# A change to a kernel

A Trainium2 kernel in Tile for eight cores. Each change is traced through the code before it is run; then its result is given, and at the end why.

## The inputs

From the reference program:

~~~python
kernel_name = 'mk_seq_postln_d1_jaxref_r8_8279a6'
~~~

The reference program's inputs, by name, type and shape, before any split over the cores:

~~~text
L0_attn_hidden_states: bfloat16 [8, 512, 256]
L0_attn_Wq: bfloat16 [256, 256]
L0_attn_Wk: bfloat16 [256, 256]
L0_attn_Wv: bfloat16 [256, 256]
L0_attn_Wo: bfloat16 [256, 256]
L0_attn_Wg1: bfloat16 [8, 256]
L0_attn_Wg2: bfloat16 [256, 8]
L0_attn_o_norm_weight: bfloat16 [8]
L0_ffn_shared_w1: bfloat16 [2, 256, 176]
L0_ffn_shared_b1: bfloat16 [2, 176]
L0_ffn_shared_w2: bfloat16 [2, 176, 256]
L0_ffn_shared_b2: bfloat16 [2, 256]
L0_ffn_routed_w1: bfloat16 [16, 256, 176]
L0_ffn_routed_b1: bfloat16 [16, 176]
L0_ffn_routed_w2: bfloat16 [16, 176, 256]
L0_ffn_routed_b2: bfloat16 [16, 256]
L0_ffn_centroids: bfloat16 [16, 256]
L0_ffn_bias: bfloat16 [16]
~~~

## The kernel

This version passes the check below. Lines that stand in the diff are not repeated here, as marked.

~~~python
import numpy as np
import concourse.bass as bass
import concourse.tile as tile
from concourse import mybir
F32 = mybir.dt.float32
BF = mybir.dt.bfloat16
ALU = mybir.AluOpType
ACTF = mybir.ActivationFunctionType
AX = mybir.AxisListType
PSUM = bass.MemoryType.PSUM
P = 128
NT = 4
H = 32
BIG = 1.0e30
SCALE = float(1.0 / np.sqrt(8.0))
def input_shard_spec():
    return {"L0_attn_hidden_states": (("core_a", "core_b", "hbm"), None, None)}
def _const_table():
    p = np.arange(P)
    cols = {}
    parts = []
    at = 0
    def add(name, a):
        nonlocal at
        a = np.asarray(a, np.float32).reshape(P, -1)
        cols[name] = (at, at + a.shape[1])
        at += a.shape[1]
        parts.append(a)
    inv = 1.0 / 10000.0 ** (np.arange(0, 8, 2, dtype=np.float32) / 8.0)
    rot = np.zeros((P, NT, 16), np.float32)
    for j in range(NT):
        ang = (j * P + p).astype(np.float32)[:, None] * inv[None, :].astype(np.float32)
        rot[:, j, 0:4] = rot[:, j, 4:8] = np.cos(ang)
# ... lines 34 to 40 stand in the diff
    for j in range(NT):
        for n in range(16):
            kc[:, j, n] = np.where(4 * j + p // 32 == n, -BIG, 0.0)
        kc[:, j, 16] = 1.0
    add("kc", kc)
    q = np.arange(P)
    add("qsel", np.where((p[:, None] < 4) & (q[None, :] // 32 == p[:, None]), 1.0, 0.0))
    gm = np.zeros((P, NT, 16), np.float32)
    for j in range(NT):
        for r in range(4):
            gm[r, j, 4 * j + r + 1:] = -BIG
            gm[r, j, 4 * j + r] = BIG
    add("gm", gm)
    add("exp8", np.where((p[:, None] < 16) & (q[None, :] // 8 == p[:, None]), 0.125, 0.0))
    add("ones2", np.where(p[:, None] < 2, 1.0, 0.0) * np.ones((1, P)))
    return np.concatenate(parts, 1), cols
def bc(ap, shape):
    return ap.to_broadcast(shape)
def kernel(tc, ins, outs):
    nc = tc.nc
    pe, dve, act, pool = nc.tensor, nc.vector, nc.scalar, nc.gpsimd
    def full(h):
        return h[tuple(slice(None) for _ in h.shape)]
    A = lambda n: full(ins["L0_attn_" + n])
    M = lambda n: full(ins["L0_ffn_" + n])
    x_d = A("hidden_states")
    out_d = outs[0]
    table, cols = _const_table()
    table_d = nc.inline_tensor(table)
# ... lines 70 to 93 stand in the diff
        with nc.allow_non_contiguous_dma(reason="352 biases"):
# ... lines 95 to 220 stand in the diff
            t2 = wp.tile([P, 64, 2, 4], F32, name="rt2")
            b4 = bq[:].rearrange("p (h d) -> p h d", d=8)
            b5 = bq[:].rearrange("p (h t d) -> p h t d", t=2, d=4)
# ... lines 224 to 260 stand in the diff
                          skip_group_check=True)
# ... lines 262 to 352 stand in the diff
            act.activation(e[:], b[:], ACTF.Exp, scale=-1.0)
            dve.tensor_scalar(e[:], e[:], 1.0, None, ALU.add)
            sc = wp.tile([P, 16], F32, name="sc")
            dve.reciprocal(sc[:], e[:])
# ... lines 357 to 362 stand in the diff
            dve.tensor_reduce(dn[:], gt[:], axis=AX.X, op=ALU.add)
            dve.tensor_scalar(dn[:], dn[:], 1e-8, None, ALU.max)
# ... lines 365 to 407 stand in the diff
                (recv,) = cc.sems
# ... lines 409 to 436 stand in the diff
~~~

## The check

Each version is built for the chip and then run in the instruction-level simulator with its race detector on. The run must end, and the outputs must be finite and agree with the reference within bounds. A version can fail by a data race, a semaphore race, a deadlock, NaN or inf, wrong values, a read of memory that it has not written, or a refusal by the build. The simulator fills memory that was never written with NaN and refuses most reads of bytes that still belong to an earlier tile. Tile gives a tile its slot at its first write; tiles of one tag take their slots in the order in which the code first writes them, while other ready work may be reordered; a deadlock over slots is found when the kernel is built.

## Change 1, to the kernel above

~~~diff
--- before.py
+++ after.py
@@ -34,7 +34,6 @@
         rot[:, j, 8:12] = -np.sin(ang)
         rot[:, j, 12:16] = np.sin(ang)
     add("rot", rot)
-    add("ident", np.eye(P))
     add("avg", (p[:, None] // 32 == np.arange(4)[None, :]) / 32.0)
     add("hmask", (p[:, None] // 8 == np.arange(16)[None, :]))
     kc = np.zeros((P, NT, 24), np.float32)
@@ -70,24 +69,32 @@
     with tc.sbuf_pool(name="const", bufs=1) as cp, \
             tc.sbuf_pool(name="work", bufs=2) as wp, \
             tc.tile_pool(name="ps", bufs=1, space=PSUM) as pp:
+        act.preload_act_table_set("natural_log_exp_and_others")
         xin = cp.tile([P, NT, 256], BF, name="xin")
-        nc.sync.dma_start(out=xin[:], in_=x_d[0].rearrange("(j p) d -> p j d", p=P))
+        xv = x_d[0].rearrange("(j p) d -> p j d", p=P)
+        wraw = cp.tile([P, 4, 2, 256], BF, name="wraw")
         cst = cp.tile([P, table.shape[1]], F32, name="cst")
-        nc.scalar.dma_start(out=cst[:], in_=table_d[:, :])
-        wraw = cp.tile([P, 4, 2, 256], BF, name="wraw")
-        for n, w in enumerate(("Wq", "Wk", "Wv", "Wo")):
-            (nc.sync if n % 2 else nc.scalar).dma_start(
-                out=wraw[:, n], in_=A(w).rearrange("(t p) i -> p t i", p=P))
+        rot_w = cols["rot"][1]
+        def load_w(q, n, w):
+            q.dma_start(out=wraw[:, n], in_=A(w).rearrange("(t p) i -> p t i", p=P))
+        nc.sync.dma_start(out=xin[:, 0], in_=xv[:, 0])
+        load_w(nc.scalar, 0, "Wq")
+        load_w(nc.sync, 1, "Wk")
+        nc.scalar.dma_start(out=cst[:, :rot_w], in_=table_d[:, :rot_w])
+        load_w(nc.sync, 2, "Wv")
         wg1 = cp.tile([8, 256], BF, name="wg1")
-        nc.sync.dma_start(out=wg1[:], in_=A("Wg1")[:, :])
+        nc.scalar.dma_start(out=wg1[:], in_=A("Wg1")[:, :])
         wg2 = cp.tile([P, 2, 8], BF, name="wg2")
         nc.sync.dma_start(out=wg2[:], in_=A("Wg2").rearrange("(t p) r -> p t r", p=P))
+        nc.scalar.dma_start(out=cst[:, rot_w:], in_=table_d[:, rot_w:])
+        nc.sync.dma_start(out=xin[:, 1:], in_=xv[:, 1:])
+        load_w(nc.sync, 3, "Wo")
         onw8 = cp.tile([P, 8], BF, name="onw8")
-        nc.scalar.dma_start(out=onw8[:], in_=A("o_norm_weight")[None, :].to_broadcast([P, 8]))
+        nc.sync.dma_start(out=onw8[:], in_=A("o_norm_weight")[None, :].to_broadcast([P, 8]))
         rbias = cp.tile([P, 16], BF, name="rbias")
-        nc.scalar.dma_start(out=rbias[:], in_=M("bias")[None, :].to_broadcast([P, 16]))
+        nc.sync.dma_start(out=rbias[:], in_=M("bias")[None, :].to_broadcast([P, 16]))
         cen = cp.tile([16, 256], BF, name="cen")
-        nc.scalar.dma_start(out=cen[:], in_=M("centroids")[:, :])
+        nc.sync.dma_start(out=cen[:], in_=M("centroids")[:, :])
         b1r = cp.tile([P, 22], BF, name="b1r")
         nc.sync.dma_start(out=b1r[:], in_=M("routed_b1").flatten().rearrange("(p j) -> p j", p=P))
         sb1r = cp.tile([88, 4], BF, name="sb1r")
@@ -95,126 +102,151 @@
             nc.sync.dma_start(out=sb1r[:], in_=M("shared_b1").flatten().rearrange("(q p) -> p q", p=88))
         rb2 = cp.tile([P, 256], BF, name="rb2")
         sb2 = cp.tile([P, 256], BF, name="sb2")
-        pool.memset(rb2[:], 0.0)
-        pool.memset(sb2[:], 0.0)
+        dve.memset(rb2[:], 0.0)
+        dve.memset(sb2[:], 0.0)
         nc.sync.dma_start(out=rb2[0:16, :], in_=M("routed_b2")[:, :])
         nc.sync.dma_start(out=sb2[0:2, :], in_=M("shared_b2")[:, :])
         w1 = cp.tile([P, 2, 16, 176], BF, name="w1")
         w2 = cp.tile([P, 22, 256], BF, name="w2")
         w1s = cp.tile([P, 2, 2, 176], BF, name="w1s")
         w2s = cp.tile([88, 4, 256], BF, name="w2s")
-        nc.sync.dma_start(out=w1s[:], in_=M("shared_w1").rearrange("n (p t) f -> p n t f", t=2))
-        nc.sync.dma_start(out=w2s[:], in_=M("shared_w2").rearrange("n (q p) d -> p (n q) d", p=88))
-        for e in range(0, 16, 4):
-            for t in range(2):
-                nc.sync.dma_start(out=w1[:, t, e:e + 4],
-                                  in_=M("routed_w1")[e:e + 4].rearrange("e (p t) f -> p t e f", t=2)[:, t])
         w2v = M("routed_w2").rearrange("e f d -> (e f) d").rearrange("(p j) d -> p j d", p=P)
         nc.sync.dma_start(out=w2[:, 0:11], in_=w2v[:, 0:11])
         nc.sync.dma_start(out=w2[:, 11:22], in_=w2v[:, 11:22])
+        for e in range(0, 16, 4):
+            for t in range(2):
+                nc.sync.dma_start(out=w1[:, t, e:e + 4],
+                                  in_=M("routed_w1")[e:e + 4].rearrange("e (p t) f -> p t e f", t=2)[:, t])
+        nc.sync.dma_start(out=w1s[:], in_=M("shared_w1").rearrange("n (p t) f -> p n t f", t=2))
+        nc.sync.dma_start(out=w2s[:], in_=M("shared_w2").rearrange("n (q p) d -> p (n q) d", p=88))
         def C(name):
             a, b = cols[name]
             return cst[:, a:b]
-        ident = C("ident")
         rot = C("rot").rearrange("p (j c) -> p j c", j=NT)
         avg = C("avg")
         hmask = C("hmask")
+        kcv = C("kc").rearrange("p (j c) -> p j c", j=NT)
         identb = cp.tile([P, P], BF, name="identb")
-        dve.tensor_copy(identb[:], ident)
+        ident = cp.tile([P, P], F32, name="ident")
         gmb = cp.tile([P, NT, 16], BF, name="gmb")
-        pool.tensor_copy(gmb[:], C("gm").rearrange("p (j n) -> p j n", j=NT))
         qselb = cp.tile([P, P], BF, name="qselb")
-        pool.tensor_copy(qselb[:], C("qsel"))
         exp8b = cp.tile([P, P], BF, name="exp8b")
-        pool.tensor_copy(exp8b[:], C("exp8"))
         ones2b = cp.tile([P, P], BF, name="ones2b")
-        pool.tensor_copy(ones2b[:], C("ones2"))
         qaug = [cp.tile([P, H, 32], BF, name=f"qaug{j}") for j in range(NT)]
         kaug = [cp.tile([P, H, 32], BF, name=f"kaug{j}") for j in range(NT)]
         qaT = [cp.tile([P, 8, P], BF, name=f"qaT{j}") for j in range(NT)]
         kaT = [cp.tile([P, 8, P], BF, name=f"kaT{j}") for j in range(NT)]
         vaug = [cp.tile([P, H, 9], BF, name=f"vaug{j}") for j in range(NT)]
-        kcv = C("kc").rearrange("p (j c) -> p j c", j=NT)
-        for j in range(NT):
-            pool.tensor_copy(kaug[j][:, :, 8:32], bc(kcv[:, j][:, None, :], [P, H, 24]))
-            pool.memset(qaug[j][:, :, 8:32], 0.0)
-            pool.memset(vaug[j][:, :, 8:9], 1.0)
-        def ps_bank(dt=F32, shape=(P, 512), tag="mm", bufs=2):
-            return pp.tile(list(shape), dt, name="t_" + tag, tag=tag, bufs=bufs)
-        xT = cp.tile([P, 2, NT * P], BF, name="xT")
-        for t in range(2):
-            b = ps_bank(BF, (P, NT * P))
-            for j in range(NT):
-                pe.transpose(b[:, j * P:(j + 1) * P], xin[:, j, t * P:(t + 1) * P], identb[:])
-            act.copy(xT[:, t], b[:])
+        xT = cp.tile([P, 2, NT, P], BF, name="xT")
         wT = cp.tile([P, 2, 4, 256], BF, name="wT")
-        for n in range(3):
-            b = ps_bank(BF, (P, 2, 256))
-            for t in range(2):
-                for o in range(2):
-                    pe.transpose(b[:, t, o * P:(o + 1) * P], wraw[:, n, o, t * P:(t + 1) * P], identb[:])
-            dve.tensor_copy(wT[:, :, n], b[:])
-        wg2T = cp.tile([8, 256], BF, name="wg2T")
-        b = ps_bank(BF, (P, 2, P))
-        for t in range(2):
-            pe.transpose(b[:8, t], wg2[:, t], identb[:])
-        act.copy(wg2T[:], b[:8].rearrange("p t q -> p (t q)"))
-        b = ps_bank(F32, (P, 2, 256))
-        for t in range(2):
-            pe.matmul(b[:, t], wg1[:, t * P:(t + 1) * P], wg2T[:], start=True, stop=True)
-        act.copy(wT[:, :, 3], b[:])
         woT = cp.tile([P, 2, 256], BF, name="woT")
-        def late_setup():
-            onwc = cp.tile([P, 8], F32, name="onwc")
-            dve.tensor_copy(onwc[:], onw8[:])
-            b = ps_bank(BF, (P, 2, 256))
-            onb = cp.tile([P, 2, 256], BF, name="onb")
-            dve.tensor_tensor(onb[:].rearrange("p o (h d) -> p (o h) d", d=8),
-                              wraw[:, 3].rearrange("p o (h d) -> p (o h) d", d=8),
-                              bc(onwc[:, None, :], [P, 64, 8]), ALU.mult)
-            for t in range(2):
-                for o in range(2):
-                    pe.transpose(b[:, t, o * P:(o + 1) * P], onb[:, o, t * P:(t + 1) * P], identb[:])
-            dve.tensor_copy(woT[:], b[:])
         cenT = cp.tile([P, 2, 16], F32, name="cenT")
-        b1f = cp.tile([P, 22], F32, name="b1f")
         nb1 = cp.tile([P, 22], F32, name="nb1")
         sb1 = cp.tile([88, 4], F32, name="sb1")
         rbf = cp.tile([P, 16], F32, name="rbf")
         c8 = cp.tile([P, 256], BF, name="c8")
         diag = cp.tile([P, 22, P], BF, name="diag")
+        kmT = cp.tile([P, 2, 16], F32, name="kmT")
+        eps = cp.tile([P, 1], F32, name="eps")
+        fin = cp.tile([P, NT, 256], BF, name="fin")
+        allout = cp.tile([P, NT, 8, 256], BF, name="allout")
+        qk = [None] * NT
+        lsg = [None] * NT
+        x1 = [None] * NT
+        x1T = [None] * NT
+        G = [None] * NT
+        opsum = [None] * NT
+        obs = [None] * NT
+        def bank(dt=F32, shape=(P, 512), tag="mm", bufs=2):
+            return pp.tile(list(shape), dt, name="t_" + tag, tag=tag, bufs=bufs)
+        def copy(eng, out, in_):
+            (act.copy if eng is act else eng.tensor_copy)(out, in_)
+        def consts():
+            dve.memset(ident[:], 1.0)
+            pool.affine_select(out=ident[:], in_=ident[:], pattern=[[1, P]], compare_op=ALU.is_equal,
+                               fill=0.0, base=0, channel_multiplier=-1)
+            pool.tensor_copy(identb[:], ident[:])
+            dve.memset(kmT[:], 0.0)
+            dve.memset(eps[:], 1e-5)
+            dve.memset(qaug[0][:, :, 8:32], 0.0)
+            dve.memset(vaug[0][:, :, 8:9], 1.0)
+        def fill(j):
+            pool.tensor_copy(kaug[j][:, :, 8:32], bc(kcv[:, j][:, None, :], [P, H, 24]))
+            if j:
+                pool.memset(qaug[j][:, :, 8:32], 0.0)
+                pool.memset(vaug[j][:, :, 8:9], 1.0)
+        def consts2():
+            pool.tensor_copy(gmb[:], C("gm").rearrange("p (j n) -> p j n", j=NT))
+            pool.tensor_copy(qselb[:], C("qsel"))
+            pool.tensor_copy(exp8b[:], C("exp8"))
+            pool.tensor_copy(ones2b[:], C("ones2"))
+        def x_transposed(j, eng):
+            b = bank(BF, (P, 2, P))
+            for t in range(2):
+                pe.transpose(b[:, t], xin[:, j, t * P:(t + 1) * P], identb[:])
+            copy(eng, xT[:, :, j], b[:])
+        def w_transposed(n, eng):
+            b = bank(BF, (P, 2, 256))
+            for t in range(2):
+                for o in range(2):
+                    pe.transpose(b[:, t, o * P:(o + 1) * P], wraw[:, n, o, t * P:(t + 1) * P], identb[:])
+            copy(eng, wT[:, :, n], b[:])
+        def wg_transposed():
+            wg2T = cp.tile([8, 256], BF, name="wg2T")
+            b = bank(BF, (P, 2, P))
+            for t in range(2):
+                pe.transpose(b[:8, t], wg2[:, t], identb[:])
+            act.copy(wg2T[:], b[:8].rearrange("p t q -> p (t q)"))
+            yield
+            b = bank(F32, (P, 2, 256))
+            for t in range(2):
+                pe.matmul(b[:, t], wg1[:, t * P:(t + 1) * P], wg2T[:], start=True, stop=True)
+            act.copy(wT[:, :, 3], b[:])
+            yield
+        def wo_setup():
+            onb = cp.tile([P, 2, 256], BF, name="onb")
+            pool.tensor_tensor(onb[:].rearrange("p o (h d) -> p (o h) d", d=8),
+                               wraw[:, 3].rearrange("p o (h d) -> p (o h) d", d=8),
+                               bc(onw8[:, None, :], [P, 64, 8]), ALU.mult)
+            yield
+            yield
+            b = bank(BF, (P, 2, 256))
+            for t in range(2):
+                for o in range(2):
+                    pe.transpose(b[:, t, o * P:(o + 1) * P], onb[:, o, t * P:(t + 1) * P], identb[:])
+            dve.tensor_copy(woT[:], b[:])
+            yield
         def moe_setup():
             cenf = cp.tile([16, 256], F32, name="cenf")
-            dve.tensor_copy(cenf[:], cen[:])
-            b = ps_bank(F32, (P, 2, 16))
+            pool.tensor_copy(cenf[:], cen[:])
+            pool.tensor_scalar(nb1[:], b1r[:], -1.0, None, ALU.mult)
+            pool.tensor_copy(sb1[:], sb1r[:])
+            pool.tensor_copy(rbf[:], rbias[:])
+            yield
+            b = bank(F32, (P, 2, 16))
             for t in range(2):
                 pe.transpose(b[:, t], cenf[:, t::2], ident[:16, :16])
             dve.tensor_copy(cenT[:], b[:])
-            dve.tensor_copy(b1f[:], b1r[:])
-            dve.tensor_scalar(nb1[:], b1r[:], -1.0, None, ALU.mult)
-            dve.tensor_copy(sb1[:], sb1r[:])
-            dve.tensor_copy(rbf[:], rbias[:])
+            yield
+        def bias_setup():
             for k in range(0, 22, 2):
                 pool.tensor_tensor(diag[:, k:k + 2], bc(identb[:, None, :], [P, 2, P]),
                                    bc(b1r[:, k:k + 2, None], [P, 2, P]), ALU.mult)
-            b = ps_bank(F32, (P, 256))
+                if k % 4 == 2:
+                    yield
+        def bias_setup2():
+            b = pp.tile([P, 256], F32, name="yacc", tag="y", bufs=1)
             pe.matmul(b[:], exp8b[:], rb2[:], start=True, stop=False)
             for k in range(22):
                 pe.matmul(b[:], diag[:, k], w2[:, k], start=False, stop=(k == 21))
+                if k % 4 == 3:
+                    yield
             dve.tensor_copy(c8[:], b[:])
-        kmT = cp.tile([P, 2, 16], F32, name="kmT")
-        dve.memset(kmT[:], 0.0)
-        qk = [None] * NT
-        sg = [None] * NT
-        def proj(j):
-            bq = ps_bank(F32, (P, 512))
-            bv = ps_bank(F32, (P, 512))
-            for t in range(2):
-                lhs = xT[:, t, j * P:(j + 1) * P]
-                pe.matmul(bq[:], lhs, wT[:, t, 0:2], start=(t == 0), stop=(t == 1))
-            for t in range(2):
-                lhs = xT[:, t, j * P:(j + 1) * P]
-                pe.matmul(bv[:], lhs, wT[:, t, 2:4], start=(t == 0), stop=(t == 1))
+            yield
+        def proj(j, evac):
+            bq = bank()
+            for t in range(2):
+                pe.matmul(bq[:], xT[:, t, j], wT[:, t, 0:2], start=(t == 0), stop=(t == 1))
             f = wp.tile([P, 64, 8], F32, name="qkf", bufs=NT)
             qk[j] = f
             t1 = wp.tile([P, 64, 8], F32, name="rt1")
@@ -224,37 +256,50 @@
             dve.tensor_tensor(t1[:], b4, bc(rot[:, j, None, 0:8], [P, 64, 8]), ALU.mult)
             dve.tensor_tensor(t2[:, :, 0], b5[:, :, 1], bc(rot[:, j, None, 8:12], [P, 64, 4]), ALU.mult)
             dve.tensor_tensor(t2[:, :, 1], b5[:, :, 0], bc(rot[:, j, None, 12:16], [P, 64, 4]), ALU.mult)
-            dve.tensor_tensor(f[:], t1[:], t2[:].rearrange("p h t d -> p h (t d)"), ALU.add)
-            pool.tensor_copy(kaug[j][:, :, 0:8], f[:, 32:64])
-            pool.tensor_copy(qaug[j][:, :, 0:8], f[:, 0:32])
+            t2f = t2[:].rearrange("p h t d -> p h (t d)")
+            dve.tensor_tensor(kaug[j][:, :, 0:8], t1[:, 32:64], t2f[:, 32:64], ALU.add)
+            dve.tensor_tensor(qaug[j][:, :, 0:8], t1[:, 0:32], t2f[:, 0:32], ALU.add)
+            pool.tensor_tensor(f[:], t1[:], t2f, ALU.add)
+            yield
+            bv = bank()
+            for t in range(2):
+                pe.matmul(bv[:], xT[:, t, j], wT[:, t, 2:4], start=(t == 0), stop=(t == 1))
             act.copy(vaug[j][:, :, 0:8], bv[:, 0:256].rearrange("p (h d) -> p h d", d=8))
-            e = wp.tile([P, 256], F32, name="sge")
-            act.activation(e[:], bv[:, 256:512], ACTF.Exp, scale=-1.0)
-            dve.tensor_scalar(e[:], e[:], 1.0, None, ALU.add)
-            s = wp.tile([P, 256], F32, name="sg", bufs=NT)
-            dve.reciprocal(s[:], e[:])
-            sg[j] = s
-            b = ps_bank(BF, (P, 8, P))
+            l = wp.tile([P, 256], F32, name="lsg", bufs=NT)
+            act.activation(l[:], bv[:, 256:512], ACTF.Exp, scale=-1.0)
+            act.activation(l[:], l[:], ACTF.Ln, bias=1.0)
+            lsg[j] = l
+            yield
+            b = bank(BF, (P, 8, P))
             for g in range(8):
                 pe.transpose(b[:, g], kaug[j][:, 4 * g:4 * g + 4].rearrange("p h c -> p (h c)"), identb[:])
-            act.copy(kaT[j][:], b[:])
-            b = ps_bank(F32, (P, 2, 4))
+            copy(evac, kaT[j][:], b[:])
+            yield
+            b = bank(F32, (P, 2, 4))
             for t in range(2):
                 pe.matmul(b[:, t], f[:, 32 + 16 * t:48 + 16 * t].rearrange("p h d -> p (h d)"),
                           avg, start=True, stop=True)
             dve.tensor_copy(kmT[:, :, 4 * j:4 * j + 4], b[:])
-        def gate(j):
+            yield
+        def q_transposed(j, evac):
+            b = bank(BF, (P, 8, P))
+            for g in range(8):
+                pe.transpose(b[:, g], qaug[j][:, 4 * g:4 * g + 4].rearrange("p h c -> p (h c)"), identb[:])
+            copy(evac, qaT[j][:], b[:])
+            yield
+        def gate(j, evac):
             n = 4 * (j + 1)
-            b = ps_bank(F32, (P, 2, P))
-            for t in range(2):
-                pe.transpose(b[:, t], qk[j][:, 16 * t:16 * t + 16].rearrange("p h d -> p (h d)"), ident)
+            b = bank(F32, (P, 2, P))
+            for t in range(2):
+                pe.transpose(b[:, t], qk[j][:, 16 * t:16 * t + 16].rearrange("p h d -> p (h d)"), ident[:])
             qT = wp.tile([P, 2, P], F32, name="qT")
             act.copy(qT[:], b[:])
             kbd = wp.tile([P, 2, 16, n], F32, name="kbd")
             for t in range(2):
                 dve.tensor_tensor(kbd[:, t], bc(kmT[:, t, None, 0:n], [P, 16, n]),
                                   bc(hmask[:, :, None], [P, 16, n]), ALU.mult)
-            b = ps_bank(F32, (P, 32, n))
+            yield
+            b = bank(F32, (P, 32, n))
             pe.matmul(b[:], qselb[:], bc(gmb[:, j, None, 0:n], [P, 32, n]), start=True, stop=True)
             for t in range(2):
                 pe.matmul(b[:, 16 * t:16 * t + 16], qT[:, t], kbd[:, t], start=False, stop=True,
@@ -262,91 +307,71 @@
             m8 = wp.tile([P, 32, 8], F32, name="m8")
             for h in range(H):
                 dve.max(m8[:, h], b[:, h])
+                if h % 8 == 7:
+                    yield
             dve.tensor_tensor(qaug[j][:, :, 8:8 + n], b[:], bc(m8[:, :, 3:4], [P, 32, n]), ALU.is_lt)
-        def attn(j):
-            b = ps_bank(BF, (P, 8, P))
-            for g in range(8):
-                pe.transpose(b[:, g], qaug[j][:, 4 * g:4 * g + 4].rearrange("p h c -> p (h c)"), identb[:])
-            act.copy(qaT[j][:], b[:])
-            o = pp.tile([P, H, 9], F32, name="o", tag="o", bufs=1)
-            nk = j + 1
-            hb = 4 // nk
-            for g0 in range(0, 8, hb):
-                for r0 in (0, 2):
-                    s = pp.tile([P, 2, 512], F32, name="s", tag="s", bufs=2)
-                    for a in range(hb):
-                        for i in range(nk):
-                            for b2 in range(2):
-                                r = r0 + b2
-                                pe.matmul(s[:, b2, (a * nk + i) * P:(a * nk + i + 1) * P],
-                                          kaT[i][32 * r:32 * r + 32, g0 + a],
-                                          qaT[j][32 * r:32 * r + 32, g0 + a],
-                                          start=True, stop=True)
-                    w = hb * nk * P
-                    pT = wp.tile([P, 2, hb, nk, P], BF, name="pT", bufs=4)
-                    act.activation(pT[:].rearrange("p b a i q -> p b (a i q)"), s[:, :, 0:w], ACTF.Exp, scale=SCALE)
-                    dg = pT[:, :, :, j].rearrange("p b a q -> p (b a) q")
-                    pool.affine_select(out=dg, in_=dg, pattern=[[0, 2 * hb], [1, P]], compare_op=ALU.is_ge,
-                                       fill=0.0, base=0, channel_multiplier=-1)
-                    for b2 in range(2):
-                        for a in range(hb):
-                            h = 4 * (g0 + a) + r0 + b2
-                            for i in range(nk):
-                                pe.matmul(o[:, h], pT[:, b2, a, i], vaug[i][:, h],
-                                          start=(i == 0), stop=(i == nk - 1))
-            return o
-        def rstd_of(out, in_, scale, bias):
-            act.activation(out, in_, ACTF.Ln, scale=scale, bias=bias)
-            act.activation(out, out, ACTF.Exp, scale=-0.5)
-        eps = cp.tile([P, 1], F32, name="eps")
-        dve.memset(eps[:], 1e-5)
-        zero = cp.tile([P, 1], F32, name="zero")
-        dve.memset(zero[:], 0.0)
-        x1 = [None] * NT
-        x1T = [None] * NT
-        G = [None] * NT
+            yield
+            yield
+            yield from q_transposed(j, evac)
         def layernorm(y, out):
             st = wp.tile([P, 6], F32, name="st")
             dve.bn_stats(st[:], y)
             mv = wp.tile([P, 2], F32, name="mv")
             dve.bn_aggr(mv[:], st[:])
             r = wp.tile([P, 1], F32, name="r")
-            rstd_of(r[:], mv[:, 1:2], 1.0, eps[:])
+            act.activation(r[:], mv[:, 1:2], ACTF.Ln, bias=eps[:])
+            act.activation(r[:], r[:], ACTF.Exp, scale=-0.5)
             dve.tensor_scalar(out, y, mv[:, 0:1], r[:], ALU.subtract, ALU.mult)
-        def post(j, o):
+        def pv_done(j):
             ob = wp.tile([P, H, 9], F32, name="ob")
-            dve.tensor_copy(ob[:], o[:])
+            dve.tensor_copy(ob[:], opsum[j][:])
+            obs[j] = ob
+        def post(j):
+            ob = obs[j]
             sq = wp.tile([P, H, 9], F32, name="sq")
-            dve.tensor_tensor(sq[:], ob[:], ob[:], ALU.mult)
+            (dve if j == 3 else pool).tensor_tensor(sq[:], ob[:], ob[:], ALU.mult)
+            yield
             ss = wp.tile([P, H], F32, name="ss")
             dve.tensor_reduce(ss[:], sq[:, :, 0:8], axis=AX.X, op=ALU.add)
             u = wp.tile([P, H], F32, name="u")
             dve.scalar_tensor_tensor(u[:], sq[:, :, 8], 8.0e-6, ss[:], ALU.mult, ALU.add)
-            rstd_of(u[:], u[:], 0.125, zero[:])
-            on = wp.tile([P, H, 8], F32, name="on")
-            dve.tensor_tensor(on[:], ob[:, :, 0:8], bc(u[:, :, None], [P, H, 8]), ALU.mult)
+            act.activation(u[:], u[:], ACTF.Ln, scale=0.125)
+            yield
+            w = wp.tile([P, H, 8], F32, name="wl")
+            dve.scalar_tensor_tensor(w[:], bc(u[:, :, None], [P, H, 8]), 0.5,
+                                     lsg[j][:].rearrange("p (h d) -> p h d", d=8), ALU.mult, ALU.add)
+            act.activation(w[:], w[:], ACTF.Exp, scale=-1.0)
             ai = wp.tile([P, 256], BF, name="ai")
-            dve.tensor_tensor(ai[:], on[:].rearrange("p h d -> p (h d)"), sg[j][:], ALU.mult)
-            b = ps_bank(BF, (P, 2, P))
+            dve.tensor_tensor(ai[:].rearrange("p (h d) -> p h d", d=8), ob[:, :, 0:8], w[:], ALU.mult)
+            yield
+            yield
+            b = bank(BF, (P, 2, P))
             for t in range(2):
                 pe.transpose(b[:, t], ai[:, t * P:(t + 1) * P], identb[:])
             aT = wp.tile([P, 2, P], BF, name="aT")
             dve.tensor_copy(aT[:], b[:])
-            b = ps_bank(F32, (P, 256))
+            yield
+            b = bank(F32, (P, 256))
             for t in range(2):
                 pe.matmul(b[:], aT[:, t], woT[:, t], start=(t == 0), stop=(t == 1))
             y = wp.tile([P, 256], F32, name="y")
             dve.tensor_tensor(y[:], b[:], xin[:, j], ALU.add)
             x1[j] = wp.tile([P, 256], F32, name="x1", bufs=NT)
             layernorm(y[:], x1[j][:])
-            b = ps_bank(F32, (P, 2, P))
-            for t in range(2):
-                pe.transpose(b[:, t], x1[j][:, t::2], ident)
+            yield
+            yield
+            b = bank(F32, (P, 2, P))
+            for t in range(2):
+                pe.transpose(b[:, t], x1[j][:, t::2], ident[:])
             xf = wp.tile([P, 2, P], F32, name="xf")
+            x1T[j] = wp.tile([P, 2, P], BF, name="x1T", bufs=NT)
             dve.tensor_copy(xf[:], b[:])
-            x1T[j] = wp.tile([P, 2, P], BF, name="x1T", bufs=NT)
-            pool.tensor_copy(x1T[j][:], xf[:])
-            b = ps_bank(F32, (P, 16))
+            if j == 3:
+                dve.tensor_copy(x1T[j][:], b[:])
+            else:
+                pool.tensor_copy(x1T[j][:], xf[:])
+            yield
+            b = bank(F32, (P, 16))
             for t in range(2):
                 pe.matmul(b[:], xf[:, t], cenT[:, t], start=(t == 0), stop=(t == 1))
             e = wp.tile([P, 16], F32, name="e")
@@ -357,6 +382,7 @@
             dve.tensor_tensor(sc[:], sc[:], rbf[:], ALU.add)
             m8 = wp.tile([P, 8], F32, name="mr8")
             dve.max(m8[:], sc[:])
+            yield
             gt = wp.tile([P, 16], F32, name="gt")
             dve.scalar_tensor_tensor(gt[:], sc[:], m8[:, 3:4], sc[:], ALU.is_ge, ALU.mult)
             dn = wp.tile([P, 1], F32, name="dn")
@@ -365,43 +391,55 @@
             dve.reciprocal(dn[:], dn[:])
             g8 = wp.tile([P, 16, 8], BF, name="g8")
             dve.tensor_scalar(g8[:], bc(gt[:, :, None], [P, 16, 8]), dn[:], None, ALU.mult)
-            b = ps_bank(BF, (P, P))
+            yield
+            yield
+            b = bank(BF, (P, P))
             pe.transpose(b[:], g8[:].rearrange("p e a -> p (e a)"), identb[:])
             G[j] = wp.tile([P, P], BF, name="G", bufs=NT)
             dve.tensor_copy(G[j][:], b[:])
-        fin = cp.tile([P, NT, 256], BF, name="fin")
-        allout = cp.tile([P, NT, 8, 256], BF, name="allout")
+            yield
         def moe(j):
             y = pp.tile([P, 256], F32, name="yacc", tag="y", bufs=1)
-            first = True
-            for k0 in range(0, 22, 4):
-                ks = range(k0, min(k0 + 4, 22))
-                b = ps_bank(F32, (P, 4, P))
-                for k in ks:
-                    for t in range(2):
-                        pe.matmul(b[:, k - k0], w1[:, t].rearrange("p e (a k) -> p (e a) k", k=22)[:, :, k],
-                                  x1T[j][:, t], start=(t == 0), stop=(t == 1))
-                h = wp.tile([P, 4, P], BF, name="h", bufs=3)
-                for k in ks:
-                    dve.scalar_tensor_tensor(h[:, k - k0], b[:, k - k0], nb1[:, k:k + 1], G[j][:], ALU.max, ALU.mult)
-                for k in ks:
-                    pe.matmul(y[:], h[:, k - k0], w2[:, k], start=first, stop=False)
-                    first = False
-            b = ps_bank(F32, (P, 4, P))
-            for k in range(4):
-                for t in range(2):
-                    pe.matmul(b[:88, k], w1s[:, k // 2, t, (k % 2) * 88:(k % 2) * 88 + 88], x1T[j][:, t],
-                              start=(t == 0), stop=(t == 1))
-            h = wp.tile([P, 4, P], BF, name="h", bufs=3)
-            for k in range(4):
-                dve.tensor_scalar(h[:88, k], b[:88, k], sb1[:, k:k + 1], 0.0, ALU.add, ALU.max)
-            for k in range(4):
-                pe.matmul(y[:], h[:88, k], w2s[:, k], start=False, stop=False)
+            pending = []
+            state = {"first": True}
+            def second(last=False):
+                h, lhs, rhs = pending.pop(0)
+                for a, w in zip(lhs, rhs):
+                    pe.matmul(y[:], a, w, start=state["first"], stop=False)
+                    state["first"] = False
+            for k0 in range(0, 26, 2):
+                b = bank(F32, (P, 2, P))
+                h = wp.tile([P, 2, P], BF, name="h", bufs=4)
+                if k0 < 22:
+                    for k in (k0, k0 + 1):
+                        for t in range(2):
+                            pe.matmul(b[:, k - k0], w1[:, t].rearrange("p e (a k) -> p (e a) k", k=22)[:, :, k],
+                                      x1T[j][:, t], start=(t == 0), stop=(t == 1))
+                    for k in (k0, k0 + 1):
+                        dve.scalar_tensor_tensor(h[:, k - k0], b[:, k - k0], nb1[:, k:k + 1], G[j][:],
+                                                 ALU.max, ALU.mult)
+                    pending.append((h, [h[:, 0], h[:, 1]], [w2[:, k0], w2[:, k0 + 1]]))
+                else:
+                    q = k0 - 22
+                    for k in (0, 1):
+                        for t in range(2):
+                            pe.matmul(b[:88, k], w1s[:, q // 2, t, k * 88:k * 88 + 88], x1T[j][:, t],
+                                      start=(t == 0), stop=(t == 1))
+                    for k in (0, 1):
+                        dve.tensor_scalar(h[:88, k], b[:88, k], sb1[:, q + k:q + k + 1], 0.0, ALU.add, ALU.max)
+                    pending.append((h, [h[:88, 0], h[:88, 1]], [w2s[:, q], w2s[:, q + 1]]))
+                if len(pending) > 2:
+                    second()
+                yield
+            while pending:
+                second()
+                yield
             pe.matmul(y[:], ones2b[:], sb2[:], start=False, stop=False)
             pe.matmul(y[:], G[j][:], c8[:], start=False, stop=True)
             z = wp.tile([P, 256], F32, name="z")
             dve.scalar_tensor_tensor(z[:], x1[j][:], 2.0, y[:], ALU.mult, ALU.add)
             layernorm(z[:], fin[:, j])
+            yield
         groups = [list(range(8))]
         def send(j):
             with tc.collective(replica_groups=groups, shared_outs=[allout[:, j]], sems=1) as cc:
@@ -409,28 +447,120 @@
                 cc.remote_dma_broadcast_einops(allout[:, j], fin[:, j], remote_sem=recv, repeat="R p f -> S p R f")
                 cc.wait_inc(recv, 16, acquire=[allout[:, j]])
             nc.sync.dma_start(out=out_d[:, j * P:(j + 1) * P, :].rearrange("b p d -> p b d"), in_=allout[:, j])
-        proj(0)
-        o0 = attn(0)
-        proj(1)
-        gate(1)
-        late_setup()
-        moe_setup()
-        post(0, o0)
-        o1 = attn(1)
-        proj(2)
-        gate(2)
-        post(1, o1)
-        moe(0)
-        o2 = attn(2)
-        proj(3)
-        gate(3)
-        send(0)
-        moe(1)
-        post(2, o2)
-        o3 = attn(3)
-        send(1)
-        moe(2)
-        send(2)
-        post(3, o3)
-        moe(3)
-        send(3)
+            yield
+        class Stream:
+            def __init__(self):
+                self.q = []
+            def add(self, *gens):
+                self.q.extend(gens)
+            def step(self, n=1):
+                for _ in range(n):
+                    while self.q:
+                        try:
+                            next(self.q[0])
+                            break
+                        except StopIteration:
+                            self.q.pop(0)
+            def drain(self):
+                while self.q:
+                    self.step()
+        def wait(n):
+            for _ in range(n):
+                yield
+        s1, s2 = Stream(), Stream()
+        lag = []
+        def pv():
+            j, pT, heads, nk, last = lag.pop(0)
+            if opsum[j] is None:
+                opsum[j] = pp.tile([P, H, 9], F32, name="o", tag="o", bufs=1)
+            o = opsum[j]
+            for h, b2, a in heads:
+                for i in range(nk):
+                    pe.matmul(o[:, h], pT[:, b2, a, i], vaug[i][:, h], start=(i == 0), stop=(i == nk - 1))
+            if last:
+                pv_done(j)
+            return last
+        def attention(j, n1, n2, on_last):
+            nk = j + 1
+            hb = 4 // nk
+            slots = [(g0, r0) for g0 in range(0, 8, hb) for r0 in (0, 2)]
+            for g0, r0 in slots:
+                s = pp.tile([P, 2, 512], F32, name="s", tag="s", bufs=2)
+                for a in range(hb):
+                    for i in range(nk):
+                        for b2 in range(2):
+                            r = r0 + b2
+                            pe.matmul(s[:, b2, (a * nk + i) * P:(a * nk + i + 1) * P],
+                                      kaT[i][32 * r:32 * r + 32, g0 + a], qaT[j][32 * r:32 * r + 32, g0 + a],
+                                      start=True, stop=True)
+                w = hb * nk * P
+                pT = wp.tile([P, 2, hb, nk, P], BF, name="pT", bufs=4)
+                act.activation(pT[:].rearrange("p b a i q -> p b (a i q)"), s[:, :, 0:w], ACTF.Exp, scale=SCALE)
+                dg = pT[:, :, :, j].rearrange("p b a q -> p (b a) q")
+                pool.affine_select(out=dg, in_=dg, pattern=[[0, 2 * hb], [1, P]], compare_op=ALU.is_ge,
+                                   fill=0.0, base=0, channel_multiplier=-1)
+                heads = [(4 * (g0 + a) + r0 + b2, b2, a) for b2 in range(2) for a in range(hb)]
+                lag.append((j, pT, heads, nk, (g0, r0) == slots[-1]))
+                if len(lag) > 2:
+                    if pv():
+                        on_last(j - 1)
+                s1.step(n1)
+                s2.step(n2)
+        with tc.manual_schedule(engines={mybir.EngineType.PE, mybir.EngineType.Activation,
+                                         mybir.EngineType.DVE, mybir.EngineType.Pool}):
+            consts()
+            x_transposed(0, act)
+            w_transposed(0, dve)
+            w_transposed(1, act)
+            fill(0)
+            p0 = proj(0, dve)
+            next(p0)
+            w_transposed(2, act)
+            for _ in wg_transposed():
+                pass
+            x_transposed(1, act)
+            fill(1)
+            p1 = proj(1, dve)
+            next(p1)
+            next(p0)
+            next(p0)
+            for _ in q_transposed(0, dve):
+                pass
+            consts2()
+            next(p0)
+            next(p1)
+            for j in (2, 3):
+                x_transposed(j, act)
+                fill(j)
+            s1.add(p1, gate(1, dve))
+            attention(0, 2, 0, None)
+            s1.drain()
+            s1.add(proj(2, act), gate(2, act))
+            s2.add(wo_setup(), moe_setup(), bias_setup())
+            def on_last(j):
+                if j == 0:
+                    s1.add(post(0))
+                elif j == 1:
+                    s1.add(post(1))
+                else:
+                    s1.add(post(2))
+            attention(1, 2, 1, on_last)
+            s1.q, rest = [g for g in s1.q], None
+            s1.drain()
+            s1.add(proj(3, act), gate(3, act))
+            s2.add(bias_setup2(), moe(0))
+            attention(2, 2, 1, on_last)
+            s1.drain()
+            s2.add(send(0), moe(1), send(1), moe(2), send(2))
+            attention(3, 1, 2, on_last)
+            while lag:
+                pv()
+                s2.step(2)
+            s1.add(post(3))
+            while s1.q:
+                s1.step()
+                s2.step()
+            s2.drain()
+            for g in (moe(3), send(3)):
+                for _ in g:
+                    pass
~~~

### Trace

1. The diff, hunk by hunk:
   - Host table: the `ident` block leaves `cst`.
   - Loads: `xin` and `cst` arrive in pieces, on the same queues as before; some other loads change queue. The activation table is preloaded.
   - Constants: `ident` becomes its own tile, and fills move into `consts`, `fill` and `consts2`.
   - Setup, `proj`, `gate`, `post`, `moe` and `send` become generators. The sigmoid goes through `Ln`/`Exp`.
   - PSUM tags stay `mm` 2, `o` 1, `s` 2, `y` 1. `bias_setup2` now uses `y`, and `h` has 4 bufs of half the size.
   - Tail: `Stream`, `lag`, `pv` and `attention` run under `tc.manual_schedule` for PE, Activation, DVE and Pool.

2. Are the split loads complete? `rot` is the first block added: 4 x 16 = 64 columns, so `rot_w` is 64. `cst[:, :rot_w]` and `cst[:, rot_w:]` cover the table. `xin[:, 0]` and `xin[:, 1:]` cover four slices, and `load_w` is called for n = 0, 1, 2, 3. No other use of `C("ident")` is printed: the `gate` and `post` transposes and `ident[:16, :16]` now use the tile.

3. Is the new identity right? `dve.memset(ident[:], 1.0)` comes first; then `affine_select` with `pattern=[[1, P]]`, `channel_multiplier=-1` and `is_equal` keeps cells where q - p = 0 and fills 0.0 elsewhere. `identb` is copied from it before the first transpose. Pool touches only SBUF here.

4. PSUM size: `mm` takes 2 banks, `o` 1 (32 x 9 x 4 = 1152 bytes), `s` 2 x 2 and `y` 1. The sum is 8, exactly the banks there are. The `(P, 8, P)` BF tile is 2048 bytes, one bank.

5. Startup reads. The first `next(p0)` reads `xT[:, :, 0]` and `wT` 0 and 1, all copied above it. The second reads `wT` 2 and 3, written by `w_transposed(2)` and `wg_transposed`. `kaug[0]` columns 8:32 come from `fill(0)`, columns 0:8 from the DVE add; `qaug[0]` and `vaug[0]` are filled in `consts`. By `attention(0)`, `p0` has made four steps, so `kaT[0]`, `vaug[0]` and `kmT[:, :, 0:4]` exist, and `q_transposed(0)` wrote `qaT[0]`. The two steps left in `p1` run in `s1` before `gate(1)`, and `s1.drain()` ends both before `attention(1)`.

6. Does `lag` cross tiles? `attention(0)` has hb = 4 and 4 slots, so two pops leave two entries; `last` is not reached and the `None` callback is not called. In `attention(1)` (8 slots) the first pop takes slot 3 of j = 0, the second slot 4, which runs `pv_done(0)` and `on_last(0)`. Only the third pop writes `o` for j = 1, after the copy of `o` 0. `on_last(j - 1)` therefore names the right tile, also at j = 2 and 3 (16 slots each). At most three entries wait, and `pT` has 4 bufs.

7. Does `post(0)` read `woT` or `cenT` too early? `proj(2)` yields 4 times and `gate(2)` 8, so at two steps a slot `post(0)` starts in slot 7. `s2` does `wo_setup` in slots 1 to 3 and `moe_setup` in 4 and 5. Both tiles are emitted before `post(0)` begins.

8. Does `moe(2)` outrun `post(2)`? After `attention(1)`, `bias_setup` stands at k = 10. In `attention(2)` the 16 `s2` steps are two for `bias_setup`, six for its tail joined with `bias_setup2`, and eight of `moe(0)`'s sixteen. `moe(0)` starts in slot 9, after `post(0)` was drained. `attention(3)` has 32 `s2` steps: 8 end `moe(0)`, 1 is `send(0)`, 16 are `moe(1)`, 1 is `send(1)`; step 27, in slot 14, opens `moe(2)`. `post(2)` enters in slot 2, and its twelve yields run through slot 13, where `G[2]` is written. The margin is one slot, with `x1T[2]` earlier. `moe(3)` follows the loop that drains `post(3)`.

9. Can fixed order lock slots? They can lock if a tile is held across yields while its tag runs out and its last reader stands behind work that waits for the next tile's first write or for what follows it. In `gate` the score bank `b` lives over four `dve.max` yields. In `attention(1)` it is written at `s1` step 6 (slot 3) and last read at step 10 (slot 5, before that slot's `s2` step). Between them `s2` takes just one `mm` bank, in `wo_setup`, and frees it; `cenT`'s bank comes after `is_lt`. In `attention(2)` the same slots 3 to 5 see `s2` in `bias_setup2`, on tag `y`. `post` and `moe` hold no `mm` bank over a yield. So each slot's release precedes its reuse in program order.

10. The remaining tags: `moe` holds two pending `h` plus the new one, three of 4. `y` passes from `bias_setup2` to `moe(0)` to the next in one stream. `ob` of j = 2 reuses j = 0's slot, whose reader was drained. `qkf` and `lsg` have NT slots.

11. PSUM bits. The skill page on PSUM says a first matmul clears the bits of its whole bank over the quadrants written. In `pv` each head's nk matmuls are contiguous, so a later head's clear harms no open sum. `y` has its bank alone, and `state["first"]` starts it once. In `s`, one bank meets one row group, since r = r0 + b2 with r0 fixed per tile.

12. Values. `l` = ln(1 + exp(-x)); `w` = exp(-(0.5 ln(u/8) + l)) = rsqrt(u/8) times the sigmoid, which `ai` multiplies by `ob`. That equals the removed product. Shared experts: q = 0 and 2 give `w1s` rows 0 and 1, halves k x 88, bias column q + k and `w2s` q, q + 1, matching the old k = 0..3.

13. Is `bias=1.0` legal? The Trainium skill's ScalarE page takes scale and bias as immediates or per-partition pointers, and one named set holds exp and ln; that set is preloaded. Whether the builder accepts these spellings is not printed.

14. `send` under fixed order: its middle lines are left out. All eight cores run the same sequence, each `fin[:, j]` is written by the `moe` step before its `send`, and `allout[:, j]` differs per j.

15. Weighing: no fault was found. The riskiest new access is `moe(2)` reading `G[2]`, closed by `s2.step(n2)` first reaching it in slot 14 against `post(2)` ending in slot 13. Residual doubt lies in the collective within the manual schedule and in builder checks. The forecast is a pass.

Verdict before the run: it passes the check (chance of passing: 80 in 100).

### Result

The version passed the check.

## Why change 1 passed

A near version deadlocked:

~~~text
concourse.bass_interp.DeadlockException: Deadlock detected!
Tile o_541 (needed by I-542, InstMatmult from kernel.py::476) is waiting for a slot of tag 'o' (without tag= or offset=, a tile's tag is its name) of pool 'ps' (bufs=1); all of that tag's slots are held by o_390.
If the tiles on a line above must be live at the same time, raise bufs= for their tag or give some of them another tag.
Core 0, ins I-543, InstMatmult from kernel.py::476 deadlocked waiting for instruction I-542, InstMatmult from kernel.py::476 to start in instruction I-543
[cut]
~~~

From that version to this one:

~~~diff
--- before.py
+++ after.py
@@ -157,4 +157,5 @@
         G = [None] * NT
         opsum = [None] * NT
+        obs = [None] * NT
         def bank(dt=F32, shape=(P, 512), tag="mm", bufs=2):
             return pp.tile(list(shape), dt, name="t_" + tag, tag=tag, bufs=bufs)
@@ -322,8 +323,10 @@
             act.activation(r[:], r[:], ACTF.Exp, scale=-0.5)
             dve.tensor_scalar(out, y, mv[:, 0:1], r[:], ALU.subtract, ALU.mult)
+        def pv_done(j):
+            ob = wp.tile([P, H, 9], F32, name="ob")
+            dve.tensor_copy(ob[:], opsum[j][:])
+            obs[j] = ob
         def post(j):
-            o = opsum[j]
-            ob = wp.tile([P, H, 9], F32, name="ob")
-            dve.tensor_copy(ob[:], o[:])
+            ob = obs[j]
             sq = wp.tile([P, H, 9], F32, name="sq")
             (dve if j == 3 else pool).tensor_tensor(sq[:], ob[:], ob[:], ALU.mult)
@@ -475,4 +478,6 @@
                 for i in range(nk):
                     pe.matmul(o[:, h], pT[:, b2, a, i], vaug[i][:, h], start=(i == 0), stop=(i == nk - 1))
+            if last:
+                pv_done(j)
             return last
         def attention(j, n1, n2, on_last):
~~~

The place most likely to break is the single-slot `o` tag (`bufs=1`) under `tc.manual_schedule`. The last matmul batch of one tile is popped late, inside the next tile's `attention`.

In `attention(1)`, slot 1 pops the third batch of j = 0 and slot 2 pops its last. Slot 3 then makes the first write to the new `o`. The line `if last: pv_done(j)` runs `dve.tensor_copy(ob[:], opsum[j][:])` within slot 2's `pv`, so the last reader of the old `o` is written before that matmul.

The near version kept this copy inside `post(j)`. There, `on_last(0)` only queues `post(0)` in `s1`, behind `proj(2)` and `gate(2)`. Those take 4 + 8 steps at two per slot, so the copy comes in slot 7 while `o` is needed in slot 3.

Its message fits: `o_541` waits for the one slot, held by `o_390`, and I-543 waits for I-542 to start. Tile j = 0 to j = 1 is the first reuse of that slot. PE stands at that matmul in its given order, while on DVE the copy stands behind the `dve.max` calls of `gate(2)`, which read a bank that PE fills only after that matmul.

The rule comes from the message and the code: in a fixed order, a slot's last reader must not stand behind work that waits for instructions after the next tile's first write, and issuing it before that write ensures this.

The trace in hindsight. Step 6 decided it: it placed `pv_done(0)` in the second pop and the new `o` in the third, which is the order the near version lacked. Step 15 ranks `G[2]` as the riskiest access instead; that margin also recounts correctly (12 yields, slots 2 to 13, first use in slot 14).

Step 14 is false in "its middle lines are left out". The whole of `send` is printed: `(recv,) = cc.sems` in the kernel excerpt, the rest in the diff.

The result settles the doubts in steps 13 and 15 about the builder's spellings and the collective under the manual schedule, for the simulator only; a chip run is not run.

To carry over. When work is split into interleaved generators under a fixed engine order, check for each single-slot tag that its last read is issued before the next tile's first write. Count the queued steps standing ahead of that read.
